# A change to a kernel

A Trainium2 kernel in raw Bass. Each change is traced through the code before it is run; then its result is given, and at the end why.

## The inputs

The reference program's inputs, by name, type and shape:

~~~text
x: float32 [1250, 768]
src: int32 [41250]
dst: int32 [41250]
L0_gnn_W: float32 [768, 768]
L0_gnn_b: float32 [768]
L1_gnn_W1: float32 [768, 1024]
L1_gnn_a_src1: float32 [4, 256]
L1_gnn_a_dst1: float32 [4, 256]
L1_gnn_b1: float32 [1024]
L1_gnn_g1: float32 [1024]
L1_gnn_be1: float32 [1024]
L1_gnn_Wr1: float32 [768, 1024]
L1_gnn_br1: float32 [1024]
L1_gnn_W2: float32 [1024, 768]
L1_gnn_a_src2: float32 [1, 768]
L1_gnn_a_dst2: float32 [1, 768]
L1_gnn_b2: float32 [768]
L1_gnn_g2: float32 [768]
L1_gnn_be2: float32 [768]
L1_gnn_Wr2: float32 [1024, 768]
L1_gnn_br2: float32 [768]
~~~

## The kernel

This version passes the check below. Parts that the changes do not touch are left out, as marked.

~~~python
from contextlib import ExitStack
import concourse.bass as bass
from concourse import mybir
P = 128
N = 1250
T = -(-N // P)
NP = T * P
LAST = N - (T - 1) * P
E = 41250
ET = -(-E // P)
D = 768
KD = D // P
H, HID = 4, 256
HC = H * HID
KH = HC // P
HS = HID + 2
XS = D + 2
WSCALE = 64.0
LN_EPS = 1e-5
SOFTMAX_EPS = 1e-16
SLOPE = 0.2
NEG_BIG = -3e38
WD = 16
NB = NP // WD
SUBS = P // WD
G = 6
GP = G // 2
KSLOTS, CSLOTS = 4, 3
ETP = -(-ET // G) * G
IOTAS = 8
TAIL = 1
PACK = 10
W_LAG = 2
HELD = 5
FETCH_LAG = 4
HS_FIRST = 3
def pieces_until(b):
    return max(0, min(b + 1 - W_LAG, KD)) if b < SUBS else KD + (b + 1 - SUBS) * ((T - 1) * KD - HELD) // (NB - SUBS)
def done_block(t):
    return next(b for b in range(NB) if pieces_until(b) >= (t + 1) * KD)
FETCH = {done_block(t) + 2: t + 2 for t in range(T - 2)}
G_SHIFT = 18
G_INVERSE = -(-2 ** G_SHIFT // G)
EG = -(-ET // P)
KS = 2 * NP
PAD_DST = 2000
RANGE_BIG = 1024.0
F16_EXACT = 2048
C1 = 5
W1C = C1 * P
PSLOTS = 5
ESLOTS = 6
LEAD = 2
EVICT_AT, SUMS_AT, SCALE_AT = 4, 5, 8
NORM_AT = {9: 0, 18: 1}
TR_AT = {11: 0, 20: 1}
H1_AT = {15: 0, 26: 1}
W2_AT = (17, 21, 23, 27, 30, 33, 36, 38)
DOT_AT = {12: 4, 20: 5, 28: 6, 36: 7}
EARLY_DOTS = KH - len(DOT_AT)
EARLY = len(NORM_AT)
LAYER2 = ["tr2", "x0", "tr3", "x1", "x2", "tr4", "x3", "tr5", "x4", "tr6", "r0", "x5", "tr7", "r1", "tr8", "x6", "tr9", "x7", "x8", "x9"]
AHEAD_R = 2
WR1_AT = {5: (0,), 6: (1, 2), 7: (3,), 8: (4, 5)}
C2 = 2
W2C = C1 * P
HALVES = T // C1
E2SLOTS, F2SLOTS = 4, 2
AHEAD = 2
PAIRS = 3
R2_AFTER = {1: 5, 4: 6, 7: 7, 10: 8, 13: 9}
ATT_BANKS = [[(ch * C1 + j) % 8 for j in range(C1)] for ch in range(H)]
ATT_BANKS += [[(4 + ch * C1 + j) % 6 for j in range(C1)] for ch in range(H)]
def bank_reader(ch, j):
    users = [c * C1 + i for c in range(ch) for i in range(C1) if ATT_BANKS[c][i] == ATT_BANKS[ch][j]]
    return banks_read(users[-1] // C1, users[-1] % C1 + 1) if users else 0
def banks_read(ch, n):
    return ch * 2 * C1 + n
def bank_runs(ch):
    starts = [j for j in range(C1) if j == 0 or ATT_BANKS[ch][j] != ATT_BANKS[ch][j - 1] + 1] + [C1]
    return list(zip(starts, starts[1:]))
KB = 1024
def gnn_program(nc, x, src, dst, W0, b0, W1, a_src1, a_dst1, b1, g1, be1, Wr1, br1,
                W2, a_src2, a_dst2, b2, g2, be2, Wr2, br2, out):
    dt = mybir.dt
    f32, f16, bf16, i32, i16, u16 = dt.float32, dt.float16, dt.bfloat16, dt.int32, dt.int16, dt.uint16
    ALU, AX, ACT = mybir.AluOpType, mybir.AxisListType, mybir.ActivationFunctionType
    ds = bass.ds
    bytes_of = {f32: 4, i32: 4, f16: 2, bf16: 2, i16: 2, u16: 2}
    with ExitStack() as ctx:
        def sem(name):
            return ctx.enter_context(nc.semaphore(name))
        ARENA = 207 * KB
        arena = ctx.enter_context(nc.sbuf_tensor("arena", [P, ARENA // 4], f32))
        psum = ctx.enter_context(nc.psum_tensor("psum", [P, 8 * 512], f32))
        def at(byte, shape, dtype, parts=P):
            n = 1
            for s in shape:
                n *= s
            size = n * bytes_of[dtype]
            assert byte % 4 == 0 and byte + size <= ARENA, (byte, shape)
            v = arena[0:parts, byte // 4:byte // 4 + -(-size // 4)]
            if dtype != f32:
                v = v.bitcast(dtype)
            v = v[:, 0:n]
            if len(shape) == 2:
                v = v.rearrange("p (a b) -> p a b", a=shape[0])
# ... lines 108 to 111 left out
        def small(shape, dtype, parts=P):
            nonlocal pos
            v = at(pos, shape, dtype, parts)
            n = 1
            for s in shape:
                n *= s
            pos += -(-n * bytes_of[dtype] // 4) * 4
            return v
        ident = small([P], f32)
        SELF = (T - 1) * WD
# ... lines 122 to 150 left out
        w2a_lo = small([KH, 2], f16)
        ssum = small([C1], f32)
        rsum = small([C1], f32)
        n_groups = small([NB], i32, 1)
        thr = small([2], f32, NB)
# ... lines 156 to 158 left out
        assert pos <= 4 * KB, pos
        par_rows = at(4 * KB, [4, HC], f32)
        CT = at(20 * KB, [T, NP], u16)
        assert T * NP * 2 == 25 * KB
# ... lines 163 to 170 left out
        packed = at(late_pos + 4 * ETP, [NB], i32, 1)
        assert 4 * ETP + 4 * NB <= 16 * 10 * T + 8 * C1
        RING = G * (T * WD + P) * 2
        ring_key = [at(4 * KB + i * RING, [GP, T * WD, 2], f16) for i in range(KSLOTS)]
        ring_lo = [at(4 * KB + i * RING + G * T * WD * 2, [GP, P, 2], f16) for i in range(KSLOTS)]
        lo_io = at(125 * KB + 512, [P, 2], i16)
        KEY_IO = 4 * T * WD
        key_io = [at((17 * KB + 512 if j < SUBS // 2 else 92 * KB + 512 - SUBS // 2 * KEY_IO) + j * KEY_IO, [T * WD, 2], i16)
                  for j in range(SUBS)]
        assert KSLOTS * RING <= 13 * KB + 512 and SUBS // 2 * KEY_IO <= 2 * KB + 512
# ... lines 181 to 196 left out
        range_t, range_at, groups, g_tiles, g_latest, odd, first_up = [
            at(30 * KB + KB * i, [2 * NB if i == 0 else NB], i32, 1) for i in range(7)]
        wst0 = [at((70 + 3 * i) * KB, [D], f32) for i in range(KD)]
        c_hi = at(45 * KB, [T, NP], f16)
# ... lines 201 to 223 left out
        ee = [at(79 * KB + 2560 * i, [W1C], f32) for i in range(ESLOTS)]
        att = [at((b + 4 * j) * KB, [HC], f32) for b in (95, 126) for j in range(C1)]
        r_ld = [at(115 * KB, [HC], f32), at(119 * KB, [HC], f32)]
        h1t_hi = [at((b + 2 * j) * KB, [KH, P], f16) for b in (146, 95) for j in range(C1)]
        h1t_lo = [at((b + 2 * j) * KB, [KH, P], f16) for b in (156, 105) for j in range(C1)]
        uv_row = [[at(b * KB + 2560 * i, [W1C], f32) for i in range(2)] for b in (180, 166)]
# ... lines 230 to 262 left out
        y2 = [at(95 * KB + 3 * KB * i, [D], f32) for i in range(2)]
        y3 = [at(101 * KB + 3 * KB * i, [D], f32) for i in range(2)]
        r2_ld = [at(107 * KB, [D], f32), at(110 * KB, [D], f32)]
        def bank(i, n=512, parts=P):
            return psum[0:parts, 512 * i:512 * i + n]
# ... lines 268 to 279 left out
        p_att2 = [psum[:, 2048 * i:2048 * i + 2048].rearrange("p (j n) -> p j n", j=C2) for i in range(2)]
        x1_d = nc.dram_tensor("x1_scratch", [T, P, D], f32).ap()
        r1_d = nc.dram_tensor("r1_scratch", [T, P, HC], f32).ap()
        r2_d = nc.dram_tensor("r2_scratch", [T, P, D], f32).ap()
        neg_d = nc.dram_tensor("neg_scratch", [P, T * NP], bf16).ap()
        as_d = nc.dram_tensor("as_scratch", [8 * NP], f32).ap()
        uv_d = nc.dram_tensor("uv_scratch", [8 * NP], f32).ap()
        def everywhere(row):
            return row.rearrange("(a n) -> a n", a=1).to_broadcast([P, row.shape[0]])
        S = {n: sem(n) for n in """
# ... lines 290 to 308 left out
            def steps_done(new=0):
                nonlocal here
                here += new
                return here + before
            def enter_loop(i, steps):
                nonlocal before
                outside = (here, before)
                before = before + i * steps
                return outside
            def leave_loop(outside, rounds, steps):
                nonlocal here, before
                assert here - outside[0] == steps, (here - outside[0], steps)
                here, before = outside[0] + rounds * steps, outside[1]
# ... lines 322 to 326 left out
        W_ROWS = [(W0, KD), (W1, KD), (Wr1, KD), (W2, KH), (Wr2, KH)]
        W_FIRST = [sum(k for _, k in W_ROWS[:i]) for i in range(5)]
        W_STAGE = [wst0, wst1, wstr1, wst2, wstr2]
        W_PARTS = [[[hi[:, k, :] for k in range(kn)], [lo[:, k, :] for k in range(kn)]]
                   for hi, lo, kn in ((w0_hi, w0_lo, KD), (w1_hi, w1_lo, KD), (wr1_hi, wr1_lo, KD))] + [
                       [[w2[k][:, m, 0:D] for k in range(KH)] for m in range(2)], [wr2_hi, wr2_lo]]
        PRODUCTS = [(step[0], int(step[-1])) for step in LAYER2 if step[0] != "t"] + [("r", t) for t in range(AHEAD_R, T)]
# ... lines 334 to 338 left out
        def _(sp):
# ... lines 340 to 346 left out
            def weights(i, ks=None):
                for k in ks if ks is not None else range(W_ROWS[i][1]):
                    q = W_FIRST[i] + k
                    slots = len(W_STAGE[i])
                    before = q - (slots if k >= slots else 6)
                    if before >= 0:
                        sp.wait_ge(S["w_hi"], before + 1)
                        sp.wait_ge(S["w_lo"], before + 1)
                    sp.dma_start(W_STAGE[i][k % slots], W_ROWS[i][0][k * P:(k + 1) * P, :]).then_inc(S[f"w_in{q % 6}"], 16)
# ... lines 356 to 373 left out
            def dot_row(k):
                if k >= EARLY_DOTS:
                    sp.wait_ge(S["w2a_ok"], k - 1)
                sp.dma_start(W2_DOTS[k][0], W2[k * P:(k + 1) * P, :]).then_inc(S[f"w2a_in{k % 2}"], 16)
# ... lines 378 to 385 left out
            def rows(c, h):
                sp.wait_ge(S["uv_free"], c * H + h + 1)
                for part in range(2):
                    sp.dma_start(uv_row[h % 2][part],
                                 everywhere(uv_d[(part * H + h) * NP + c * W1C:(part * H + h) * NP + (c + 1) * W1C])).then_inc(S[f"uvr{h % 2}"], 16)
            for t in range(T):
                if t == T - 2:
# ... lines 393 to 408 left out
            def residual(t):
                if t >= 2:
                    sp.wait_ge(S["h1_ok"], t - 1)
                sp.dma_start(r_ld[t % 2], r1_d[t]).then_inc(S[f"r_in{t % 2}"], 16)
# ... lines 413 to 425 left out
            for name, row, slot in (("par_br2", br2, 3), ("par_be2", be2, 2)):
                sp.dma_start(par_rows[:, slot, 0:D], everywhere(row)).then_inc(S[name], 16)
            sp.dma_start(r_early, x1_d[0]).then_inc(S["xb_in0"], 16)
            rows(1, 1)
# ... lines 430 to 446 left out
            def r2_store(t):
                sp.wait_ge(S["r2_sb"], t + 1)
                sp.dma_start(r2_d[t], r_early if t < AHEAD_R else r2_st[t % 2]).then_inc(S[f"r2_out{t % 2}"], 16)
            r2_store(0)
            sp.wait_ge(S["r2_out0"], 16)
# ... lines 452 to 480 left out
        def _(pool):
# ... lines 482 to 505 left out
            def param(name, row, slot, n=HC):
                pool.dma_start(par_rows[:, slot, 0:n], everywhere(row)).then_inc(S[name], 16)
            flat = "h c -> (h c)"
            pool.wait_ge(S["blk_done"], NB)
# ... lines 510 to 522 left out
            pool.wait_ge(S["br1_ok"], 2)
            pool.tensor_scalar(par_rows[0:2, 3, :], par_rows[0:2, 3, :], WSCALE, None, ALU.mult).then_inc(S["br1_ok"], 1)
            pool.wait_ge(S["br1_ok"], 3)
            pool.wait_ge(S["x1_ok"], T)
# ... lines 527 to 532 left out
            pool.wait_ge(S["x1_out"], 16 * T)
            pool.tensor_copy(br1_parts, par_rows[0:2, 3, :]).then_inc(S["br1_ok"], 1)
            pool.wait_ge(S["br1_ok"], 4)
            for i in range(2):
                cols = slice(i * HC // 2, (i + 1) * HC // 2)
                pool.tensor_scalar(br1_less, br1_parts[:, cols], not_first[0:2], None, ALU.mult).then_inc(S["br1_ok"], 1)
                pool.wait_ge(S["br1_ok"], 5 + 2 * i)
                pool.tensor_tensor(br1_parts[:, cols], br1_less, par_rows[0:2, 3, cols], ALU.add).then_inc(S["br1_ok"], 1)
                pool.wait_ge(S["br1_ok"], 6 + 2 * i)
            param("par_a2s", a_src2.rearrange(flat), 3, D)
# ... lines 543 to 559 left out
            pool.sem_inc(S["ln2_rstd"], 1)
            def root(n, js):
                pool.wait_ge(S["ln2_var"], n + 1)
                pool.wait_ge(S["ln2_rstd"], n + 1)
                pool.tensor_tensor(rstd2[:, js], veps2[:, js], half[:, js], ALU.pow).then_inc(S["ln2_rstd"], 1)
            with pool.Fori(0, PAIRS) as c:
                root(c * 2, slice(0, C2))
# ... lines 567 to 571 left out
        def _(pe):
# ... lines 573 to 583 left out
            def transposes(t):
                pe.wait_ge(S[f"x_in{t}"], 16)
                if t >= 2:
                    pe.wait_ge(S["h_read"], t - 1)
                else:
                    pe.wait_ge(S["ident_ok"], 4)
                for k in range(KD):
                    last = pe.transpose(p_out[t % 2][:, k * P:(k + 1) * P], x_sb[:, t, k * P:(k + 1) * P], ident)
                last.then_inc(S["x_tr"], 1)
            def less_high(t):
                pe.wait_ge(S["xt_hi_ok"], t + 1)
                for a, b in ((0, 4), (4, KD)):
                    for k in range(a, b):
                        pe.matmul(p_out[t % 2][:, k * P:(k + 1) * P], x_sb[:, t, k * P:(k + 1) * P], ident,
                                  start=(k == a), stop=False, is_transpose=True)
                    last = pe.matmul(p_out[t % 2][:, a * P:b * P], less_h, xt_hi[:, a:b, t * P:(t + 1) * P], start=False, stop=True)
                last.then_inc(S["x_tr"], 1)
# ... lines 601 to 609 left out
            def product(o, lhs, rhs, t, kn, width, ks=None, begun=False):
                for k in ks or range(kn):
                    for n, part in enumerate(lhs):
                        for m, w in enumerate(rhs[:2 - n]):
                            for a in range(0, width, 512):
                                b = min(a + 512, width)
                                ins = pe.matmul(o[:, a:b], part[:, k, ds(t * P, P)], w[:, k, a:b],
                                                start=(not begun and k == 0 and n == 0 and m == 0), stop=(k == kn - 1 and n == 1))
                return ins
            NODE_PARTS = {"hh": (xt_hi, w0_hi), "lh": (xt_lo, w0_hi), "hl": (xt_hi, w0_lo)}
            BEGUN = {0: ("hh", "lh"), 1: ("hh",)}
            def node_parts(t, k, names, counted=False):
                for name in names:
                    part, w = NODE_PARTS[name]
                    for a, b in ((0, 512), (512, D)):
                        last = pe.matmul(p_out[t % 2][:, a:b], part[:, k, t * P:(t + 1) * P], w[:, k, a:b],
                                         start=(k == 0 and name == "hh"), stop=(k == KD - 1 and name == "hl"))
                        if counted:
                            last.then_inc(S["blk_done"], 1)
                            counted = False
                return last
# ... lines 631 to 635 left out
            def project_nodes(t, k, counted=False):
                if t == 0:
                    pe.wait_ge(S["w_lo"], k + 1)
                if k == 0:
                    pe.wait_ge(S["xt_lo_ok"], t + 1)
                last = node_parts(t, k, [name for name in NODE_PARTS if name not in BEGUN.get(t, ())], counted)
                if k == KD - 1:
                    last.then_inc(S["h_done"], 1)
# ... lines 644 to 663 left out
            def degrees(t):
                for n, made in ((0, "blk_free"), (1, "clo_ok")):
                    pe.wait_ge(S[made], t + 1 if n else (t + 1) * SUBS)
                    for k in range(T):
                        c = c_lo[:, t, k, :] if n else c_hi[:, k, t * P:(t + 1) * P]
                        last = pe.matmul(p_deg[:, n * T + t:n * T + t + 1], c, ones_h[:, 0:1], start=(k == 0), stop=(k == T - 1))
                last.then_inc(S["deg_done"], 1)
# ... lines 671 to 699 left out
            with pe.Fori(0, T // 2) as i:
                for par in range(2):
                    t = i * 2 + par
                    pe.wait_ge(S["gcn_read"], t + 1)
                    def aggregate(counts, k, low=False):
                        for n, part in enumerate((hs_hi, hs_lo)):
                            for a, b in ((0, 512), (512, D)):
                                ins = pe.matmul(p_out[par][:, a:b], counts, part[:, k, a:b],
                                                start=(not low and k == 0 and n == 0),
                                                stop=(not low and k == T - 1 and n == 1))
                        return ins
# ... lines 711 to 721 left out
            def slot_read(t, last):
                if last and last[0] == "neg":
                    pe.wait_ge(S["neg_ok"], last[1] + 1)
                elif last:
                    pe.wait_ge(S["x1t_lo_ok"], last[1] + 3)
            used = [None, None]
            for what, t, *k in X1_ORDER:
# ... lines 729 to 735 left out
                elif what == "neg":
# ... lines 737 to 740 left out
                    used[t % 2] = (what, t)
                elif what == "part":
                    if k[0] == 0:
                        if t == 0:
# ... lines 745 to 757 left out
            for t in range(T):
                o = p_x[t % 2]
                if t < 2:
                    pe.wait_ge(S["xl_read"], T + 1 + t)
                else:
                    pe.wait_ge(S["r1_read"], t - 1)
                for a in (0, 512):
# ... lines 765 to 775 left out
            def product2(o, t, rhs, ks=range(KH), width=D):
                for k in ks:
                    for n, part in enumerate((h1t_hi[t], h1t_lo[t])):
                        for m, w in enumerate(rhs[:2 - n]):
                            for a, b in ((0, 512), (512, width)):
                                ins = pe.matmul(o[:, a:b], part[:, k, :], w[k][:, a:b],
                                                start=(k == 0 and n == 0 and m == 0), stop=(k == KH - 1 and n == 1))
                return ins
            def xl2_tile(t):
                pe.wait_ge(S["h1t_lo_ok"], t + 1)
                product2(p_x[X2_SLOT[t]], t, W2_WIDE, range(KH), XS).then_inc(S["xl2_done"], 1)
            def h1_transposes(t):
                pe.wait_ge(S["h1_ok"], t + 1)
                if t:
                    pe.wait_ge(S["h1t_lo_ok"], t)
                for k in range(KH):
                    last = pe.transpose(p_h[:, k * P:(k + 1) * P], att[t][:, k * P:(k + 1) * P], ident)
                last.then_inc(S["h1_tr"], 1)
            def attend1(n):
                ch, k = n // T, n % T
                pe.wait_ge(S["pf_ok"], n + 1)
                for j in range(C1):
                    if k == 0 and bank_reader(ch, j):
                        pe.wait_ge(S["att_read"], bank_reader(ch, j))
                    elif ch == 0 and k == 0 and j in (2, 4):
                        pe.wait_ge(S["r1_read"], T - 2 + j // 2)
                    last = pe.matmul(p_att[:, ATT_BANKS[ch][j], 0:HID + 1], pf[n % PSLOTS][:, j * P:(j + 1) * P],
                                     xl[ch % H][:, k, 0:HID + 1], start=(k == 0), stop=(k == T - 1))
                last.then_inc(S["p_free"], 1)
# ... lines 805 to 810 left out
            def rows_of(column, tiles, o):
                for i, t in enumerate(tiles):
                    last = pe.matmul(o[:, i * P:(i + 1) * P], column[:, t:t + 1].to_broadcast([P, P]), ident, start=True, stop=True)
                return last
            def r2_first(t):
                product2(p_x[R2_SLOT[t]], t, W_PARTS[4], range(KH // 2))
            def r2_second(t):
                product2(p_x[R2_SLOT[t]], t, W_PARTS[4], range(KH // 2, KH)).then_inc(S["r2_done"], 1)
            def slot_free(i):
                if i < 2:
                    pe.wait_ge(S["att_read"], banks_read(2 * H - 1, C1 - 2 * (1 - i)))
                else:
                    what, t = PRODUCTS[i - 2]
                    pe.wait_ge(S["xl2_lo_ok" if what == "x" else "r2_sb"], t + 1)
            pe.wait_ge(S["w_lo"], W_FIRST[4])
            pe.wait_ge(S["w2x_ok"], 4)
            for step in LAYER2:
                t = int(step[-1])
                if step[:-1] == "tr":
                    h1_transposes(t)
                else:
                    slot_free(PRODUCTS.index((step[0], t)))
                    if step[0] == "x":
                        xl2_tile(t)
                    else:
                        pe.wait_ge(S["w_lo"], W_FIRST[4] + KH)
                        r2_first(t)
                        r2_second(t)
            for t in range(AHEAD_R, T):
                slot_free(PRODUCTS.index(("r", t)))
                r2_first(t)
                if t == AHEAD_R:
                    pe.wait_ge(S["as2_ok"], 1)
                    rows_of(asd[:, 0, :], range(8), p_as2[0])
                    rows_of(asd[:, 0, :], range(8, T), p_as2[1]).then_inc(S["as2_rows"], 1)
                elif t in UV2_AT:
                    half = UV2_AT.index(t)
                    pe.wait_ge(S["uv2_ok"], 1)
                    if half:
                        pe.wait_ge(S["uvr2"], 2)
                    for part in range(2):
                        last = rows_of(uv[:, part, :], range(half * C1, (half + 1) * C1), p_row2[part])
                    last.then_inc(S["uv2_rows"], 1)
                r2_second(t)
            pe.wait_ge(S["xl2_ones"], 1)
            pe.wait_ge(S["uvr2"], 2 * HALVES)
            for t in range(T):
                c, j = t // C2, t % C2
                if t in (1, 2):
                    pe.wait_ge(S["r2_sb"], T - 2 + t)
                if c >= 2:
                    pe.wait_ge(S["att2_read"], c - 1)
                for part in (((512, D), (0, 512)) if t == T - 1 else (None,)):
                    for k in range(T):
                        n = t // C1 * T + k
                        if t % C1 == 0:
                            pe.wait_ge(S["pl2_ok"], n + 1)
                        for m, (p, xl2, ones) in enumerate(((pp_hi, xl2_hi, 1), (pp_hi, xl2_lo, 0), (pp_lo, xl2_hi, 1))):
                            for a, b in ((part,) if part else ((0, 512), (512, D))):
                                b += ones if b == D else 0
                                last = pe.matmul(p_att2[c % 2][:, j, a:b], p[n][:, t % C1 * P:(t % C1 + 1) * P], xl2[:, k, a:b],
                                                 start=(k == 0 and m == 0), stop=(k == T - 1 and m == 2))
                    last.then_inc(S["att2_done"], 1)
        @block.scalar
        def _(act):
            def cast(out_, in_, signal, scale=1.0):
                act.activation(out_, in_, ACT.Copy, scale=scale).then_inc(signal, 1)
            def weights(i, ks=None):
                for k in ks if ks is not None else range(W_ROWS[i][1]):
                    q = W_FIRST[i] + k
                    act.wait_ge(S[f"w_in{q % 6}"], 16 * (q // 6 + 1))
                    cast(W_PARTS[i][0][k], W_STAGE[i][k % len(W_STAGE[i])], S["w_hi"], WSCALE)
            def xt_high(t):
                act.wait_ge(S["x_tr"], t + 1 if t < 2 else t + 3)
                cast(xt_hi[:, :, t * P:(t + 1) * P], p_out[t % 2].rearrange("p (k n) -> p k n", k=KD), S["xt_hi_ok"])
            def xt_rest(t):
                act.wait_ge(S["x_tr"], t + 3)
                cast(xt_lo[:, :, t * P:(t + 1) * P], p_out[t % 2].rearrange("p (k n) -> p k n", k=KD), S["xt_lo_ok"])
            def node_evict(t):
                act.wait_ge(S["h_done"], t + 1)
                cast(h_sb[:, t, :], p_out[t % 2], S["h_read"], 1 / WSCALE)
            xt_high(0)
            xt_high(1)
            weights(0, [0])
            xt_rest(0)
            weights(0, [1])
            xt_rest(1)
            weights(0, range(2, KD))
            for b in range(NB):
                t, j = b // SUBS, b % SUBS
                act.wait_ge(S["blk_done"], b + 1)
                for m, signal in ((CT, "ct_ok"), (c_hi, "blk_free")):
                    cast(m[:, :, b * WD:(b + 1) * WD], p_c[b % CSLOTS].rearrange("p (k j) -> p k j", k=T), S[signal])
                if b in FETCH:
                    xt_high(FETCH[b])
                for n in range(T - 1):
                    if done_block(n) == b:
# ... lines 908 to 923 left out
            def r1_evict(t):
                act.wait_ge(S["r1_done"], t + 1)
                if t >= 2:
                    act.wait_ge(S[f"r1_out{t % 2}"], 16 * (t // 2))
                cast(r_st[t % 2], p_x[t % 2], S["r1_read"], 1 / WSCALE)
# ... lines 929 to 931 left out
            def xl2_high(t):
                act.wait_ge(S["xl2_done"], t + 1)
                cast(xl2_hi[:, t, 0:D], p_x[X2_SLOT[t]][:, 0:D], S["xl2_hi_ok"], 1 / WSCALE)
            def h1_high(t):
                act.wait_ge(S["h1_tr"], t + 1)
                cast(h1t_hi[t], p_h.rearrange("p (k n) -> p k n", k=KH), S["h1t_hi_ok"])
            def evict(ch):
                act.wait_ge(S["p_free"], (ch + 1) * T)
                for a, b in bank_runs(ch):
                    first = ATT_BANKS[ch][a]
                    act.activation(ssum[:, a:b], p_att[:, first:first + b - a, HID:HID + 1].rearrange("p j n -> p (j n)"), ACT.Copy)
                for j in range(C1):
                    cast(att[ch // H * C1 + j][:, ch % H * HID:(ch % H + 1) * HID], p_att[:, ATT_BANKS[ch][j], 0:HID], S["att_read"])
            def scale(ch):
                act.wait_ge(S["rsum_ok"], ch + 1)
                act.wait_ge(S["att_read"], banks_read(ch, C1))
                for j in range(C1):
                    part = att[ch // H * C1 + j][:, ch % H * HID:(ch % H + 1) * HID]
                    act.activation(part, part, ACT.Copy, scale=rsum[:, j:j + 1]).then_inc(S["att_read"], 1)
            def exps(n):
                ch, k, s = n // T, n % T, n % ESLOTS
                if k == EVICT_AT and ch:
                    evict(ch - 1)
                if k == SCALE_AT and ch:
                    scale(ch - 1)
                act.wait_ge(S["larger_ok"], n + 1)
                act.activation(ee[s], ee[s], ACT.Exp, bias=as_s[:, ch % H, k:k + 1]).then_inc(S["ex_ok"], 1)
# ... lines 959 to 963 left out
            for n in range(H * T):
                if n in W2_AT:
# ... lines 966 to 968 left out
                    if k == KH - 1:
                        act.wait_ge(S["w2a_split"], 2)
                        for m, part in enumerate((w2a_hi, w2a_lo)):
                            cast(w2_rows[:, :, m, D:XS], part[:, 0:KH - 1, :], S["w2x_ok"])
                            cast(w2_last[:, m, D:XS], part[:, KH - 1, :], S["w2x_ok"])
                if n in H1_AT:
                    h1_high(H1_AT[n])
# ... lines 976 to 1002 left out
            def shift_rows(half):
                act.wait_ge(S["uv2_rows"], half + 1)
                for part, row in enumerate((u2_row, v2_row)):
                    cast(row[:, half * W2C:(half + 1) * W2C], p_row2[part], S["uvr2"])
            def exps2(n):
                half, k = n // T, n % T
                if k == 0:
                    act.wait_ge(S["uvr2"], 2 * (half + 1))
                if n >= E2SLOTS:
                    act.wait_ge(S["pl2_ok"], n - E2SLOTS + 1)
                if n >= F2SLOTS:
                    act.wait_ge(S["g2_ok"], n - F2SLOTS + 1)
                for e, row, a in ((ee1[n % E2SLOTS], u2_row, asd), (ee2[n % F2SLOTS], v2_row, as_s)):
                    act.activation(e, row[:, half * W2C:(half + 1) * W2C], ACT.Exp, bias=a[:, 0, k:k + 1]).then_inc(S["ex2_ok"], 1)
            def high2(n):
                if n == T:
                    act.wait_ge(S["r2_done"], C1)
                elif n == T + 8:
                    act.wait_ge(S["r2_done"], T)
                act.wait_ge(S["pf2_ok"], n + 1)
                cast(pp_hi[n], ee1[n % E2SLOTS], S["ph2_ok"])
# ... lines 1024 to 1034 left out
        def _(dve):
            steps_done, enter_loop, leave_loop = step_count()
            def weights(i, ks=None):
                for k in ks if ks is not None else range(W_ROWS[i][1]):
                    q = W_FIRST[i] + k
                    dve.wait_ge(S[f"w_in{q % 6}"], 16 * (q // 6 + 1))
                    dve.wait_ge(S["w_hi"], q + 1)
                    dve.scalar_tensor_tensor(W_PARTS[i][1][k], W_STAGE[i][k % len(W_STAGE[i])], WSCALE, W_PARTS[i][0][k],
                                             ALU.mult, ALU.subtract).then_inc(S["w_lo"], 1)
# ... lines 1044 to 1051 left out
            dve.tensor_copy(lo_f, lo_i).then_inc(S["keys_prep"], 1)
            dve.tensor_reduce(tmm[:, 0, :], dst_f, axis=AX.X, op=ALU.min).then_inc(S["keys_prep"], 1)
            dve.tensor_reduce(tmm[:, 1, :], dst_f, axis=AX.X, op=ALU.max).then_inc(S["keys_prep"], 1)
            dve.wait_ge(S["iotas"], 1)
# ... lines 1056 to 1075 left out
            dve.wait_ge(S["dve"], steps_done(1))
            dve.tensor_reduce(span[:, 0:1], r_c, axis=AX.X, op=ALU.min).then_inc(S["dve"], 1)
            dve.wait_ge(S["dve"], steps_done(1))
            dve.tensor_reduce(span[:, 1:2], r_d, axis=AX.X, op=ALU.max).then_inc(S["dve"], 1)
# ... lines 1080 to 1085 left out
            dve.wait_ge(S["dve"], steps_done(1))
            dve.tensor_tensor(span[:, 0:1], span[:, 0:1], endm1, ALU.min).then_inc(S["ranges_f"], 1)
            dve.wait_ge(S["ranges_t"], 1)
            dve.tensor_copy(range_t, p_rng).then_inc(S["dve"], 1)
# ... lines 1090 to 1101 left out
            steps_done(1)
            dve.tensor_tensor(first_t, first_t, g_latest, ALU.min).then_inc(S["dve"], 1)
            dve.wait_ge(S["dve"], steps_done(1))
            dve.tensor_scalar(odd, first_t, 1, None, ALU.bitwise_and).then_inc(S["dve"], 1)
# ... lines 1106 to 1111 left out
            def xt_low(t):
                dve.wait_ge(S["xt_hi_ok"], t + 1)
                cols = slice(t * P, (t + 1) * P)
                dve.tensor_tensor(xt_lo[:, :, cols], p_out[t % 2].rearrange("p (k n) -> p k n", k=KD), xt_hi[:, :, cols],
                                  ALU.subtract).then_inc(S["xt_lo_ok"], 1)
# ... lines 1117 to 1127 left out
                    def pairs(v, width):
                        return v[:, ds(g, G)].rearrange("p (a c) -> p a c", c=2).unsqueeze(2).to_broadcast([P, GP, width, 2])
# ... lines 1130 to 1134 left out
            def low_counts(t):
                dve.wait_ge(S["blk_free"], (t + 1) * SUBS)
                cols = slice(t * P, (t + 1) * P)
                dve.tensor_tensor(c_lo[:, t], CT[:, :, cols], c_hi[:, :, cols], ALU.subtract).then_inc(S["clo_ok"], 1)
# ... lines 1139 to 1169 left out
            def moments(y, width, signal):
                for m in range(2):
                    ins = dve.bn_stats(stats[:, m, :], y[:, m * width // 2:(m + 1) * width // 2])
                ins.then_inc(S["dve"], 1)
                dve.wait_ge(S["dve"], steps_done(1))
                dve.bn_aggr(mv, stats.rearrange("p a b -> p (a b)")).then_inc(S["dve"], 1)
                dve.wait_ge(S["dve"], steps_done(1))
                dve.tensor_scalar(veps, mv[:, 1:2], LN_EPS, None, ALU.add).then_inc(signal, 1)
            def x1t_low(t):
                dve.wait_ge(S["x1t_hi_ok"], t + 1)
                dve.tensor_tensor(x1t_lo[:, :, t * P:(t + 1) * P], p_tr[t % 2].rearrange("p (k n) -> p k n", k=KD),
                                  x1t_hi[:, :, t * P:(t + 1) * P], ALU.subtract).then_inc(S["x1t_lo_ok"], 1)
            dve.wait_ge(S["par_b0"], 16)
            for t in range(T):
# ... lines 1184 to 1186 left out
                dve.wait_ge(S["gcn_read"], t + 3)
                dve.tensor_tensor(y, y, par_rows[:, 2, 0:D], ALU.add).then_inc(S["dve"], 1)
                if t == T - 1:
                    x1t_low(0)
# ... lines 1191 to 1197 left out
            def mask(t):
                dve.wait_ge(S["neg_tr"], t + 1)
                dve.tensor_scalar(neg[:, t, :], p_neg[t % 2], 0.0, NEG_BIG, ALU.is_equal, ALU.mult).then_inc(S["neg_ok"], 1)
            def max_as(row, col, t, out_, mask):
                dve.wait_ge(S["dve"], steps_done() - 1)
                dve.tensor_tensor_reduce(out=out_, in0=mask, in1=row, scale=1.0, scalar=NEG_BIG,
                                         op0=ALU.add, op1=ALU.max, accum_out=mx[:, col, t:t + 1]).then_inc(S["dve"], 1)
                steps_done(1)
            def project(t, heads, width, psum_, junk_, rows=(0, 1)):
                if t:
                    dve.wait_ge(S["dve"], steps_done())
                for j in range(2 * heads):
                    a = slice(j % heads * width, (j % heads + 1) * width)
                    ins = dve.tensor_tensor_reduce(out=junk_[:, j, :], in0=psum_[:, a], in1=par_rows[:, rows[j // heads], a], scale=1.0,
                                                   scalar=0.0, op0=ALU.mult, op1=ALU.add, accum_out=asd_w[:, j, t:t + 1])
                ins.then_inc(S["dve"], 1)
                steps_done(1)
            dve.wait_ge(S["par_a1s"], 16)
            dve.wait_ge(S["par_a1d"], 16)
            def xl_evict(t):
                for i, pair in enumerate(xl_pairs):
                    cols = slice(2 * i * HID, 2 * (i + 1) * HID)
                    ins = dve.scalar_tensor_tensor(pair[:, :, t, 0:HID], p_x[t % 2][:, cols].rearrange("p (h n) -> p h n", h=2), 1 / WSCALE,
                                                   par_rows[:, 2, cols].rearrange("p (h n) -> p h n", h=2), ALU.mult, ALU.add)
                ins.then_inc(S["xl_read"], 1)
# ... lines 1223 to 1245 left out
            def w2_dot(k):
                dve.wait_ge(S[f"w2a_in{k % 2}"], 16 * (k // 2 + 1))
                if k:
                    dve.wait_ge(S["w2a_ok"], k)
                for j, row in enumerate((3, 2)):
                    ins = dve.tensor_tensor_reduce(out=W2_DOTS[k][1], in0=W2_DOTS[k][0], in1=par_rows[:, row, 0:D], scale=1.0, scalar=0.0,
                                                   op0=ALU.mult, op1=ALU.add, accum_out=asd_w[:, j, k:k + 1])
                    if j == 0:
                        ins.then_inc(S["dve"], 1)
                        dve.wait_ge(S["dve"], steps_done(1))
                ins.then_inc(S["w2a_ok"], 1)
# ... lines 1257 to 1265 left out
            def shifts(heads, signal):
                ad, z, m = asd[:, heads:2 * heads, :], zz[:, 0:heads, :], mm[:, 0:heads, :]
                dve.tensor_tensor(z, mx[:, 0:heads, :], ad, ALU.add).then_inc(S["dve"], 1)
                dve.wait_ge(S["dve"], steps_done(1))
                dve.scalar_tensor_tensor(m, z, SLOPE, z, ALU.mult, ALU.max).then_inc(S["dve"], 1)
                dve.wait_ge(S["dve"], steps_done(1))
                dve.tensor_tensor(uv[:, 0:heads, :], ad, m, ALU.subtract).then_inc(S["dve"], 1)
                dve.wait_ge(S["dve"], steps_done(1))
                dve.scalar_tensor_tensor(uv[:, heads:2 * heads, :], ad, SLOPE, m, ALU.mult, ALU.subtract).then_inc(signal, 1)
# ... lines 1275 to 1283 left out
            def w2_dots_split():
                dots = asd_w[:, 0:2, 0:KH].rearrange("p j k -> p k j")
                dve.wait_ge(S["w2a_ok"], KH)
                dve.tensor_scalar(w2a_hi, dots, WSCALE, None, ALU.mult).then_inc(S["w2a_split"], 1)
                dve.wait_ge(S["w2a_split"], 1)
                dve.scalar_tensor_tensor(w2a_lo, dots, WSCALE, w2a_hi, ALU.mult, ALU.subtract).then_inc(S["w2a_split"], 1)
            def xl2_low(t):
                p = p_x[X2_SLOT[t]]
                dve.wait_ge(S["xl2_hi_ok"], t + 1)
                dve.tensor_scalar(asd[:, 0:2, t:t + 1].rearrange("p j a -> p (j a)"), p[:, D:XS], 1 / WSCALE, None, ALU.mult).then_inc(S["dve"], 1)
                steps_done(1)
                dve.scalar_tensor_tensor(xl2_lo[:, t, 0:D], p[:, 0:D], 1 / WSCALE, xl2_hi[:, t, 0:D],
                                         ALU.mult, ALU.subtract).then_inc(S["xl2_lo_ok"], 1)
            def sums(ch):
                dve.wait_ge(S["att_read"], banks_read(ch, C1))
                dve.tensor_scalar(ssum, ssum, SOFTMAX_EPS, None, ALU.add).then_inc(S["dve"], 1)
                dve.wait_ge(S["dve"], steps_done(1))
                dve.reciprocal(rsum, ssum).then_inc(S["rsum_ok"], 1)
            def larger(n):
                ch, k, s = n // T, n % T, n % ESLOTS
                if k == 0:
                    dve.wait_ge(S[f"uvr{ch % 2}"], (ch // 2 + 1) * 32)
                if n >= ESLOTS:
                    dve.wait_ge(S["pf_ok"], n - ESLOTS + 1)
                u_row, v_row = uv_row[ch % 2]
                dve.scalar_tensor_tensor(ee[s], u_row, asd[:, ch % H, k:k + 1], v_row, ALU.add, ALU.max).then_inc(S["larger_ok"], 1)
                if k == T - 1:
                    dve.wait_ge(S["larger_ok"], n + 1)
                    dve.sem_inc(S["uv_free"], 1)
            def make_weights(n):
                ch, k, s = n // T, n % T, n % ESLOTS
                if n + LEAD < 2 * H * T:
                    larger(n + LEAD)
                if k == SUMS_AT and ch:
                    sums(ch - 1)
                if n >= PSLOTS:
                    dve.wait_ge(S["p_free"], n - PSLOTS + 1)
                dve.wait_ge(S["ex_ok"], n + 1)
                dve.scalar_tensor_tensor(pf[n % PSLOTS], ee[s], 1.0, CT[:, k, ds(ch // H * W1C, W1C)],
                                         ALU.min, ALU.mult).then_inc(S["pf_ok"], 1)
            def norm_start(t):
                y = att[t]
                dve.wait_ge(S["att_read"], banks_read(t // C1 * H + H - 1, C1 + t % C1 + 1))
                moments(y, HC, S["ln_var"])
                dve.scalar_tensor_tensor(y, y, mv[:, 0:1], par_rows[:, 1, :], ALU.subtract, ALU.mult).then_inc(S["dve"], 1)
                steps_done(1)
            def norm_end(t):
                y = att[t]
                dve.wait_ge(S["ln_rstd"], t + 2)
                dve.wait_ge(S["dve"], steps_done())
                dve.scalar_tensor_tensor(y, y, rstd, par_rows[:, 0, :], ALU.mult, ALU.add).then_inc(S["dve"], 1)
                dve.wait_ge(S["dve"], steps_done(1))
                dve.wait_ge(S[f"r_in{t % 2}"], (t // 2 + 1) * 16)
                dve.scalar_tensor_tensor(y, y, 0.0, r_ld[t % 2], ALU.max, ALU.add).then_inc(S["h1_ok"], 1)
            def h1_low(t):
                dve.wait_ge(S["h1t_hi_ok"], t + 1)
                dve.tensor_tensor(h1t_lo[t], p_h.rearrange("p (k n) -> p k n", k=KH), h1t_hi[t], ALU.subtract).then_inc(S["h1t_lo_ok"], 1)
# ... lines 1341 to 1360 left out
            def xb_sum(t):
                xb = r_early if t < AHEAD_R else xb_ld[t % 2]
                dve.wait_ge(S[f"xb_in{t % 2}"], 16 * (t // 2 + 1))
                dve.tensor_tensor(xb, xb, par_rows[:, 3, 0:D], ALU.add).then_inc(S["dve"], 1)
                dve.wait_ge(S["dve"], steps_done(1))
            def r2_evict(t):
                dve.wait_ge(S["r2_done"], t + 1)
                if t >= 2:
                    dve.wait_ge(S[f"r2_out{t % 2}"], 16 * (t // 2))
                to, xb = (r_early, r_early) if t < AHEAD_R else (r2_st[t % 2], xb_ld[t % 2])
                dve.scalar_tensor_tensor(to, p_x[R2_SLOT[t]][:, 0:D], 1 / WSCALE, xb, ALU.mult, ALU.add).then_inc(S["r2_sb"], 1)
            norm_start(2)
            norm_end(2)
# ... lines 1374 to 1395 left out
            dve.wait_ge(S["par_be2"], 16)
            dve.tensor_tensor(par_rows[:, 3, 0:D], par_rows[:, 3, 0:D], par_rows[:, 2, 0:D], ALU.add).then_inc(S["dve"], 1)
            steps_done(1)
            norm_start(7)
# ... lines 1400 to 1423 left out
            dve.wait_ge(S["dve"], steps_done(1))
            dve.wait_ge(S["asr2"], 16 + 2)
            def max2(first, end):
                for i in range(first, end):
                    dve.wait_ge(S[f"x_in{i}"], 32)
                    max_as(as2_row, 0, i, junk2[i % 2], neg2[i])
            max2(0, 4)
            r2_evict(2)
            xb_sum(3)
            max2(4, 8)
            r2_evict(3)
            xb_sum(4)
            max2(8, T)
            dve.wait_ge(S["dve"], steps_done())
            shifts(1, S["uv2_ok"])
            r2_evict(4)
            xb_sum(5)
            def low2(n):
                dve.wait_ge(S["ph2_ok"], n + 1)
                dve.tensor_tensor(pp_lo[n], ee1[n % E2SLOTS], pp_hi[n], ALU.subtract).then_inc(S["pl2_ok"], 1)
            for n in range(HALVES * T):
                half, k, e = n // T, n % T, ee1[n % E2SLOTS]
                dve.wait_ge(S["ex2_ok"], n * 2 + 2)
                dve.tensor_tensor(e, e, ee2[n % F2SLOTS], ALU.max).then_inc(S["g2_ok"], 1)
                if n >= 2:
                    low2(n - 2)
                dve.wait_ge(S["g2_ok"], n + 1)
                dve.scalar_tensor_tensor(e, e, 1.0, CT[:, k, half * W2C:(half + 1) * W2C], ALU.min, ALU.mult).then_inc(S["pf2_ok"], 1)
                if n in R2_AFTER:
                    r2_evict(R2_AFTER[n])
                    if R2_AFTER[n] + 1 < T:
                        xb_sum(R2_AFTER[n] + 1)
            low2(HALVES * T - 2)
            low2(HALVES * T - 1)
            dve.wait_ge(S["par_b2"], 16)
            dve.wait_ge(S["par_g2"], 16)
            LAST_CUTS = (0, 512, D)
            def spread(j, part, ends):
                for m in part:
                    ins = dve.bn_stats(stats2[:, j, m * 6:(m + 1) * 6], y2[j][:, ends[m]:ends[m + 1]])
                return ins
            def moments2(js, pieces):
                for j in js:
                    ins = dve.bn_aggr(mv2[:, j, :], stats2[:, j, 0:6 * pieces])
                ins.then_inc(S["dve"], 1)
                dve.wait_ge(S["dve"], steps_done(1))
                dve.tensor_scalar(veps2[:, js[0]:js[-1] + 1], mv2[:, js[0]:js[-1] + 1, 1:2].rearrange("p j a -> p (j a)"), LN_EPS, None,
                                  ALU.add).then_inc(S["ln2_var"], 1)
            HALF_CUTS = (0, D // 2, D)
            def finish(first, end, n, read):
                js = [t % C2 for t in range(first, end)]
                c, a, b = first // C2, js[0], js[-1] + 1
                acc = p_att2[c % 2]
                dve.wait_ge(S["att2_done"], end)
                dve.tensor_scalar(ssum[:, a:b], acc[:, a:b, D:D + 1].rearrange("p j n -> p (j n)"), SOFTMAX_EPS, None, ALU.add).then_inc(S["dve"], 1)
                dve.wait_ge(S["dve"], steps_done(1))
                dve.reciprocal(rsum[:, a:b], ssum[:, a:b]).then_inc(S["dve"], 1)
                dve.wait_ge(S["dve"], steps_done(1))
                if end < T:
                    for j in js:
                        ins = dve.scalar_tensor_tensor(y2[j], acc[:, j, 0:D], rsum[:, j:j + 1], par_rows[:, 0, 0:D], ALU.mult, ALU.add)
                    ins.then_inc(S["att2_read"], 1)
                    dve.wait_ge(S["att2_read"], read)
                    for j in js:
                        ins = spread(j, (0, 1), HALF_CUTS)
                else:
                    j, left, right = js[0], slice(0, 512), slice(512, D)
                    dve.scalar_tensor_tensor(y2[j][:, right], acc[:, j, right], rsum[:, j:j + 1], par_rows[:, 0, right],
                                             ALU.mult, ALU.add).then_inc(S["att2_read"], 1)
                    dve.wait_ge(S["att2_read"], read)
                    spread(j, (1,), LAST_CUTS)
                    dve.wait_ge(S["att2_done"], end + 1)
                    dve.scalar_tensor_tensor(y2[j][:, left], acc[:, j, left], rsum[:, j:j + 1], par_rows[:, 0, left],
                                             ALU.mult, ALU.add).then_inc(S["att2_read"], 1)
                    dve.wait_ge(S["att2_read"], read + 1)
                    ins = spread(j, (0,), LAST_CUTS)
                ins.then_inc(S["dve"], 1)
                dve.wait_ge(S["dve"], steps_done(1))
                moments2(js, 2)
                for j in js:
                    ins = dve.scalar_tensor_tensor(y2[j], y2[j], mv2[:, j, 0:1], par_rows[:, 1, 0:D], ALU.subtract, ALU.mult)
                ins.then_inc(S["dve"], 1)
                dve.wait_ge(S["ln2_rstd"], n + 2)
                dve.wait_ge(S["dve"], steps_done(1))
                for j in js:
                    dve.wait_ge(S[f"r2_in{j}"], (c + 1) * 16)
                    dve.scalar_tensor_tensor(y2[j], y2[j], rstd2[:, j:j + 1], r2_ld[j], ALU.mult, ALU.add).then_inc(S["r2_used"], 1)
                dve.wait_ge(S["r2_used"], end)
                for j in js:
                    ins = spread(j, (0, 1), HALF_CUTS)
                ins.then_inc(S["dve"], 1)
                dve.wait_ge(S["dve"], steps_done(1))
                moments2(js, 2)
                dve.wait_ge(S["ln2_rstd"], n + 3)
                dve.wait_ge(S["out_dma"], (c * C2 + 1) * 16)
                for j in js:
                    for m in range(2 if end == T else 1):
                        cols = slice(m * D // 2, (m + 1) * D // 2) if end == T else slice(0, D)
                        dve.tensor_scalar(y3[j][:, cols], y2[j][:, cols], mv2[:, j, 0:1], rstd2[:, j:j + 1],
                                          ALU.subtract, ALU.mult).then_inc(S["out_ok"], 1)
            for c in range(PAIRS):
                finish(c * C2, (c + 1) * C2, c * 2, c + 1)
            for i in range(T - PAIRS * C2):
                t = PAIRS * C2 + i
                finish(t, t + 1, 2 * PAIRS + 2 * i, PAIRS + 1 + i)
_INS = ["x", "src", "dst", "L0_gnn_W", "L0_gnn_b", "L1_gnn_W1", "L1_gnn_a_src1", "L1_gnn_a_dst1", "L1_gnn_b1",
        "L1_gnn_g1", "L1_gnn_be1", "L1_gnn_Wr1", "L1_gnn_br1", "L1_gnn_W2", "L1_gnn_a_src2", "L1_gnn_a_dst2",
        "L1_gnn_b2", "L1_gnn_g2", "L1_gnn_be2", "L1_gnn_Wr2", "L1_gnn_br2"]
def kernel(**inputs):
# ... lines 1533 to 1538 left out
    for name in _INS:
        a = _np.ascontiguousarray(inputs[name])
        arrays[f"in_{name}_dram"] = a
        args.append(nc.dram_tensor(f"in_{name}_dram", a.shape, _mybir.dt.from_np(a.dtype), kind="ExternalInput").ap())
    out = nc.dram_tensor("out_dram", (N, D), _mybir.dt.float32, kind="ExternalOutput").ap()
# ... lines 1544 to 1547 left out
~~~

## The check

Each version is built for the chip and then run in the instruction-level simulator with its race detector on. The run must end, and the outputs must be finite and agree with the reference within bounds. A version can fail by a data race, a semaphore race, a deadlock, NaN or inf, wrong values, a read of memory that it has not written, or a refusal by the build. The simulator fills memory that was never written with NaN and refuses most reads of bytes that still belong to an earlier tile.

## Change 1, to the kernel above

~~~diff
--- before.py
+++ after.py
@@ -68,6 +68,7 @@
 E2SLOTS, F2SLOTS = 4, 2
 AHEAD = 2
 PAIRS = 3
+LAST_CUT = D + 1 - 512
 R2_AFTER = {1: 5, 4: 6, 7: 7, 10: 8, 13: 9}
 ATT_BANKS = [[(ch * C1 + j) % 8 for j in range(C1)] for ch in range(H)]
 ATT_BANKS += [[(4 + ch * C1 + j) % 6 for j in range(C1)] for ch in range(H)]
@@ -860,15 +861,16 @@
                     pe.wait_ge(S["r2_sb"], T - 2 + t)
                 if c >= 2:
                     pe.wait_ge(S["att2_read"], c - 1)
-                for part in (((512, D), (0, 512)) if t == T - 1 else (None,)):
+                whole = ((0, 512, 0), (512, D + 1, 512))
+                for part in (((LAST_CUT, D + 1, 0),), ((0, LAST_CUT, 512),)) if t == T - 1 else (whole,):
                     for k in range(T):
                         n = t // C1 * T + k
                         if t % C1 == 0:
                             pe.wait_ge(S["pl2_ok"], n + 1)
                         for m, (p, xl2, ones) in enumerate(((pp_hi, xl2_hi, 1), (pp_hi, xl2_lo, 0), (pp_lo, xl2_hi, 1))):
-                            for a, b in ((part,) if part else ((0, 512), (512, D))):
-                                b += ones if b == D else 0
-                                last = pe.matmul(p_att2[c % 2][:, j, a:b], p[n][:, t % C1 * P:(t % C1 + 1) * P], xl2[:, k, a:b],
+                            for a, b, to in part:
+                                b = min(b, D + ones)
+                                last = pe.matmul(p_att2[c % 2][:, j, to:to + b - a], p[n][:, t % C1 * P:(t % C1 + 1) * P], xl2[:, k, a:b],
                                                  start=(k == 0 and m == 0), stop=(k == T - 1 and m == 2))
                     last.then_inc(S["att2_done"], 1)
         @block.scalar
@@ -1457,7 +1459,7 @@
             low2(HALVES * T - 1)
             dve.wait_ge(S["par_b2"], 16)
             dve.wait_ge(S["par_g2"], 16)
-            LAST_CUTS = (0, 512, D)
+            LAST_CUTS = (0, LAST_CUT, D)
             def spread(j, part, ends):
                 for m in part:
                     ins = dve.bn_stats(stats2[:, j, m * 6:(m + 1) * 6], y2[j][:, ends[m]:ends[m + 1]])
@@ -1473,9 +1475,9 @@
             def finish(first, end, n, read):
                 js = [t % C2 for t in range(first, end)]
                 c, a, b = first // C2, js[0], js[-1] + 1
-                acc = p_att2[c % 2]
+                acc, sum_at = p_att2[c % 2], D if end < T else 511
                 dve.wait_ge(S["att2_done"], end)
-                dve.tensor_scalar(ssum[:, a:b], acc[:, a:b, D:D + 1].rearrange("p j n -> p (j n)"), SOFTMAX_EPS, None, ALU.add).then_inc(S["dve"], 1)
+                dve.tensor_scalar(ssum[:, a:b], acc[:, a:b, sum_at:sum_at + 1].rearrange("p j n -> p (j n)"), SOFTMAX_EPS, None, ALU.add).then_inc(S["dve"], 1)
                 dve.wait_ge(S["dve"], steps_done(1))
                 dve.reciprocal(rsum[:, a:b], ssum[:, a:b]).then_inc(S["dve"], 1)
                 dve.wait_ge(S["dve"], steps_done(1))
@@ -1487,13 +1489,13 @@
                     for j in js:
                         ins = spread(j, (0, 1), HALF_CUTS)
                 else:
-                    j, left, right = js[0], slice(0, 512), slice(512, D)
-                    dve.scalar_tensor_tensor(y2[j][:, right], acc[:, j, right], rsum[:, j:j + 1], par_rows[:, 0, right],
+                    j, left, right = js[0], slice(0, LAST_CUT), slice(LAST_CUT, D)
+                    dve.scalar_tensor_tensor(y2[j][:, right], acc[:, j, 0:D - LAST_CUT], rsum[:, j:j + 1], par_rows[:, 0, right],
                                              ALU.mult, ALU.add).then_inc(S["att2_read"], 1)
                     dve.wait_ge(S["att2_read"], read)
                     spread(j, (1,), LAST_CUTS)
                     dve.wait_ge(S["att2_done"], end + 1)
-                    dve.scalar_tensor_tensor(y2[j][:, left], acc[:, j, left], rsum[:, j:j + 1], par_rows[:, 0, left],
+                    dve.scalar_tensor_tensor(y2[j][:, left], acc[:, j, 512:512 + LAST_CUT], rsum[:, j:j + 1], par_rows[:, 0, left],
                                              ALU.mult, ALU.add).then_inc(S["att2_read"], 1)
                     dve.wait_ge(S["att2_read"], read + 1)
                     ins = spread(j, (0,), LAST_CUTS)
~~~

### Trace

1. The hunks in order.
- Constants: `LAST_CUT = D + 1 - 512`, a module-level integer.
- PE, final aggregation: `part` becomes a tuple of triples `(a, b, to)`. `to` is the PSUM column inside `p_att2[c % 2][:, j, :]`, and `b` is clipped by `min(b, D + ones)`. Semaphore `att2_done`.
- DVE: `LAST_CUTS` becomes `(0, LAST_CUT, D)`, used by `spread` into `stats2`.
- DVE `finish`: `sum_at` is `D`, or 511 for the last tile, in the read of the row sum into `ssum`.
- DVE `finish`, last-tile branch: `left` and `right` are cut at `LAST_CUT`; the PSUM reads move to `0:D - LAST_CUT` and `512:512 + LAST_CUT`.

2. Numbers. N = 1250 gives T = 10; D = 768; LAST_CUT = 257; C2 = 2; PAIRS = 3. `p_att2[i]` is 2048 fp32 columns viewed as j = 2 by n = 1024, so each j owns two whole banks of 512. Tile t = 9 has c = 4 and j = 1, hence `p_att2[0][:, 1, :]`, which is flat columns 1024..2047: bank 2 (n 0..511) and bank 3 (n 512..1023).

3. Does the new `for` header parse as intended? `A if t == T - 1 else (whole,)` selects between two iterables. For t = 9, A holds `((257, 769, 0),)` and `((0, 257, 512),)`, each a one-element tuple of a triple, so `for a, b, to in part` unpacks properly. For t = 0..8 the single `part` is `whole`, with two triples.

4. Tiles 0 to 8. First triple: a = 0, b = min(512, 768 or 769) = 512, output 0:512. Second: a = 512, b = 769 with `ones` = 1 and 768 with `ones` = 0; output 512:769 or 512:768. These are the old addresses, so the ordinary tiles are unchanged, and `sum_at` = D = 768 there because `end` is at most 9.

5. Tile 9, first part. m = 0: columns 257..768 of `xl2_hi`, 512 wide, into n 0:512, exactly bank 2. m = 1: b = 768, 511 columns of `xl2_lo` into 0:511. m = 2: 512 columns again. Does column 511 accumulate correctly though m = 1 skips it? It receives `pp_hi` times the ones column and `pp_lo` times the ones column, the same two terms as the old column 768, and its last contributor at k = 9, m = 2 carries `stop`. The one `start` is at k = 0, m = 0 and covers all 512 columns. The Trainium skill's PSUM page limits a matmul output to one bank; 512 fp32 starting on the boundary fits.

6. Tile 9, second part: a = 0, b = min(257, ...) = 257 for every m, into n 512:769, bank 3. Its `start` clears the written bits only of bank 3; bank 2 is already complete. Every column 0..768 is produced once: 257..768 first, 0..256 second.

7. Is the moving operand at column 257 legal? `xl2[:, k, 257:...]` starts at an odd element. If 2-byte, that is element-aligned even where it misses a 4-byte boundary, and the SBUF page requires only a multiple of the element size. The end, 769, is the end the old code already read.

8. Who reads column 511 and when? `att2_done` counts 1 per tile for t = 0..8, giving 9; the first part of t = 9 gives 10, the second 11. `finish(9, 10, 12, 7)` waits `att2_done` ≥ 10, then reads `acc[:, 1:2, 511:512]` in bank 2. The increment is on that part's last matmul, and the skill says matmuls complete in program order, so bank 2 is finished. The output `ssum[:, 1:2]` has the same shape as before.

9. Could DVE and PE meet in one bank? While PE writes bank 3, DVE reads `acc[:, j, 511:512]` and `acc[:, j, 0:511]`, both bank 2. Bank 3 is read only after `att2_done` ≥ 11. The old order used bank 3 then bank 2; the swap is carried on both sides. Tile 8's reads are in banks 0 and 1, apart from both.

10. Reuse of bank 2, now written earlier in the tile: `pe.wait_ge(S["att2_read"], c - 1)` asks for 3 with c = 4. The pair c = 2, tiles 4 and 5 in `p_att2[0]`, posts the third increment after its last accumulator read. This wait precedes both parts, so the order of banks does not matter.

11. Shapes of the evictions. Right: `y2[j][:, 257:768]` is 511 wide; `acc[:, j, 0:511]` is 511; the `par_rows` slice is 511. PSUM column 0 holds feature 257, so values line up. Left: 257 wide in all three, and PSUM column 512 holds feature 0. Each takes one tensor from PSUM, and outputs go to SBUF in fp32. `att2_read` reaches 7 then 8, matching `read` and `read + 1`.

12. Statistics. `spread(j, (1,), LAST_CUTS)` covers 257:768 after `att2_read` ≥ 7, and piece 0 covers 0:257 after ≥ 8. So each reads only a settled part of `y2`; `stats2` columns 6:12 and 0:6 are both filled before `moments2(js, 2)`. Do unequal pieces merge? The old pieces were 512 and 256, and six values per piece were combined properly. What is new is odd lengths, 511 and 257. If a piece is kept as two halves of three values, their counts would be 256/255 and 129/128, which matters only if the counts are ignored; unequal piece counts are already honoured. The Trainium skill does not say how this instruction treats an odd length, so a small risk remains. The second `spread` uses `HALF_CUTS`, even and unchanged.

13. Names: `LAST_CUT` is defined at module level before both uses; `LAST_CUTS` is set before `finish` runs. `acc, sum_at = p_att2[c % 2], D if end < T else 511` binds a pair, the conditional applying only to its second item.

14. Weighing. The change packs the sum column with the upper 511 features in one full bank, and every producer and consumer address moves together. The riskiest new access is the read of column 511 and 0:511 of bank 2 while PE fills bank 3; `dve.wait_ge(S["att2_done"], end)` with the bank split closes it. The leftover doubt is the odd-length statistics. The forecast is that the version passes.

Verdict before the run: it passes the check (chance of passing: 84 in 100).

### Result

The version passed the check. It also gave the right result on a Trainium2 chip.

## Why change 1 passed

A near version failed with a data race:

~~~text
PsumBankConflict: PSUM bank conflict (core 0): DVE READ(psum) and the earlier PE WRITE(psum) both use PSUM bank 2, partitions 0-31, and nothing orders them: the earlier instruction is PE instruction #4613 and engine DVE is only synchronized with PE instructions through #4583.
Prior Instruction I-6586 :  PE Matmult out=[dt.float32@psum_set+1024:[[4096, 128], [1, 256]]] in=[dt.float16@arena_set+40754:[[105984, 128], [1, 256]], dt.float16@arena_set+44032:[[105984, 128], [1, 128]]] start_tensor_calc=False stop_tensor_calc=True tile_size=(128, 128) tile_position=(0, 0)  update:S[att2_done]++1
[cut]
~~~

From that version to this one:

~~~diff
--- before.py
+++ after.py
@@ -69,5 +69,5 @@
 AHEAD = 2
 PAIRS = 3
-LAST_CUT = 256
+LAST_CUT = D + 1 - 512
 R2_AFTER = {1: 5, 4: 6, 7: 7, 10: 8, 13: 9}
 ATT_BANKS = [[(ch * C1 + j) % 8 for j in range(C1)] for ch in range(H)]
@@ -862,5 +862,6 @@
                 if c >= 2:
                     pe.wait_ge(S["att2_read"], c - 1)
-                for part in ((((LAST_CUT, 512), (512, D)), ((0, LAST_CUT),)) if t == T - 1 else (((0, 512), (512, D)),)):
+                whole = ((0, 512, 0), (512, D + 1, 512))
+                for part in (((LAST_CUT, D + 1, 0),), ((0, LAST_CUT, 512),)) if t == T - 1 else (whole,):
                     for k in range(T):
                         n = t // C1 * T + k
@@ -868,7 +869,7 @@
                             pe.wait_ge(S["pl2_ok"], n + 1)
                         for m, (p, xl2, ones) in enumerate(((pp_hi, xl2_hi, 1), (pp_hi, xl2_lo, 0), (pp_lo, xl2_hi, 1))):
-                            for a, b in part:
-                                b += ones if b == D else 0
-                                last = pe.matmul(p_att2[c % 2][:, j, a:b], p[n][:, t % C1 * P:(t % C1 + 1) * P], xl2[:, k, a:b],
+                            for a, b, to in part:
+                                b = min(b, D + ones)
+                                last = pe.matmul(p_att2[c % 2][:, j, to:to + b - a], p[n][:, t % C1 * P:(t % C1 + 1) * P], xl2[:, k, a:b],
                                                  start=(k == 0 and m == 0), stop=(k == T - 1 and m == 2))
                     last.then_inc(S["att2_done"], 1)
@@ -1475,7 +1476,7 @@
                 js = [t % C2 for t in range(first, end)]
                 c, a, b = first // C2, js[0], js[-1] + 1
-                acc = p_att2[c % 2]
+                acc, sum_at = p_att2[c % 2], D if end < T else 511
                 dve.wait_ge(S["att2_done"], end)
-                dve.tensor_scalar(ssum[:, a:b], acc[:, a:b, D:D + 1].rearrange("p j n -> p (j n)"), SOFTMAX_EPS, None, ALU.add).then_inc(S["dve"], 1)
+                dve.tensor_scalar(ssum[:, a:b], acc[:, a:b, sum_at:sum_at + 1].rearrange("p j n -> p (j n)"), SOFTMAX_EPS, None, ALU.add).then_inc(S["dve"], 1)
                 dve.wait_ge(S["dve"], steps_done(1))
                 dve.reciprocal(rsum[:, a:b], ssum[:, a:b]).then_inc(S["dve"], 1)
@@ -1490,10 +1491,10 @@
                 else:
                     j, left, right = js[0], slice(0, LAST_CUT), slice(LAST_CUT, D)
-                    dve.scalar_tensor_tensor(y2[j][:, right], acc[:, j, right], rsum[:, j:j + 1], par_rows[:, 0, right],
+                    dve.scalar_tensor_tensor(y2[j][:, right], acc[:, j, 0:D - LAST_CUT], rsum[:, j:j + 1], par_rows[:, 0, right],
                                              ALU.mult, ALU.add).then_inc(S["att2_read"], 1)
                     dve.wait_ge(S["att2_read"], read)
                     spread(j, (1,), LAST_CUTS)
                     dve.wait_ge(S["att2_done"], end + 1)
-                    dve.scalar_tensor_tensor(y2[j][:, left], acc[:, j, left], rsum[:, j:j + 1], par_rows[:, 0, left],
+                    dve.scalar_tensor_tensor(y2[j][:, left], acc[:, j, 512:512 + LAST_CUT], rsum[:, j:j + 1], par_rows[:, 0, left],
                                              ALU.mult, ALU.add).then_inc(S["att2_read"], 1)
                     dve.wait_ge(S["att2_read"], read + 1)
~~~

The weak spot is tile 9, where DVE starts reading the first part while PE still writes the second. With T = 10 the tile uses `p_att2[0][:, 1, :]`: bank 2 (n 0 to 511) and bank 3 (n 512 to 1023). The triples `((LAST_CUT, D + 1, 0),)` and `((0, LAST_CUT, 512),)` put features 257 to 767 plus the sum wholly in bank 2 and features 0 to 256 wholly in bank 3. `dve.wait_ge(S["att2_done"], end)` therefore releases a bank that PE has finished, and `end + 1` guards bank 3.

The near version cut at 256 without moving columns: its first part was `(LAST_CUT, 512), (512, D)`, in banks 2 and 3, and its second `(0, LAST_CUT)`, again in bank 2. Its message names a PE write at `psum_set+1024`, 256 columns wide, which is that second part, with `update:S[att2_done]++1`. The DVE read of bank 2 is `acc[:, j, right]`, issued after only `end`: the sum read before it, at column 768, is in bank 3, and the `left` read waits for `end + 1`. The message agrees: DVE is synchronized through #4583, 30 matmuls before #4613, and the second part is 10 times 3 matmuls. The columns are disjoint, but the bank is shared. The rule comes from the message and from the PSUM page: guard by bank and quadrant, not by address.

The trace in hindsight. The forecast was right. Steps 8 and 9 decided it: `att2_done` is 10 after the first part and 11 after the second, and the DVE reads split by bank on the same values. Step 5's count for column 511 holds: `min(b, D + ones)` skips it only for `xl2_lo`. The run settles step 12's doubt about pieces of 511 and 257 elements for this check, and the stated chip result agrees. Step 7 rested on a guess, "If 2-byte", since the declaration of `xl2_hi` is left out; the near message's float16 moving operand supports it.

To carry over. When the last PSUM tile is split so that VectorE reads one part while TensorE fills the other, map each part to its 2 KiB banks and check that no bank is in both; disjoint columns are not enough.
